# A change to a kernel

A Trainium2 kernel in raw Bass. Each change is traced through the code before it is run; then its result is given, and at the end why.

## The inputs

From the reference program:

~~~python
kernel_name = 'mk_decoder_preln_d1_seqx_r4_2eb16f'
~~~

The reference program's inputs, by name, type and shape:

~~~text
x: float32 [4, 512, 1024]
ctx_1024: float32 [4, 64, 256]
mask_SxS2_ff0: float32 [512, 64]
L0_attn_Wq: float32 [1024, 1024]
L0_attn_bq: float32 [1024]
L0_attn_Wk: float32 [512, 1024]
L0_attn_bk: float32 [512]
L0_attn_Wv: float32 [512, 1024]
L0_attn_bv: float32 [512]
L0_ffn_gate_q: int32 [3584, 1024]
L0_ffn_gate_absmax: float32 [57344]
L0_ffn_up_q: int32 [3584, 1024]
L0_ffn_up_absmax: float32 [57344]
L0_ffn_down_q: int32 [1024, 3584]
L0_ffn_down_absmax: float32 [57344]
~~~

## The kernel

This version passes the check below. Parts that the changes do not touch are left out, as marked.

~~~python
import math
import numpy as np
import concourse.bass as bass
from concourse import mybir
from contextlib import ExitStack
FP32 = mybir.dt.float32
FP16 = mybir.dt.float16
BF16 = mybir.dt.bfloat16
INT32 = mybir.dt.int32
ALU = mybir.AluOpType
ACT = mybir.ActivationFunctionType
AX_X = mybir.AxisListType.X
B, T, C = 4, 512, 1024
H, KV, D = 32, 16, 32
TC, KVX = 64, 8
M = 3584
P = 128
CT = C // P
QT = T // P
RT = B * QT
UNITS = KV // 4
PAIRS = 4
CHUNKS = 5
MC = M // P
GROUPS = MC // 2
HALF = 512
EPS = 1e-5
W_SCALE = 256.0
F_SCALE = 512.0
H_SCALE = 16.0
NEG = -1.0e30
SELF_SCALE = 1.0 / math.sqrt(H)
CROSS_SCALE = 1.0 / math.sqrt(D)
# ... lines 34 to 37 left out
def code_line(lo, hi):
    slope = np.float32(F_SCALE * (NF4[hi] - NF4[lo]) / (hi - lo))
    return float(slope), float(np.float32(F_SCALE * NF4[lo] - float(slope) * lo))
LOWER_LINES = [code_line(5, 6), code_line(3, 4), code_line(1, 2), code_line(0, 1)]
UPPER_LINES = [code_line(7, 8), code_line(9, 10), code_line(11, 12), code_line(13, 14), code_line(14, 15)]
LINES = [UPPER_LINES[0], UPPER_LINES[1], LOWER_LINES[0], LOWER_LINES[1],
         UPPER_LINES[2], LOWER_LINES[2], UPPER_LINES[3], LOWER_LINES[3], UPPER_LINES[4]]
USED_BY = [1, 3, 2, 4, 5, 6, 7, 8, 8]
NL = len(LINES)
LUT = 8
class Attention:
    def __init__(self, nc, ctx):
        def sb(name, shape, dt):
            return ctx.enter_context(nc.sbuf_tensor(name, shape, dt))
# ... lines 52 to 68 left out
def attention(nc, t, dram):
    with ExitStack() as ctx:
        def sb(name, shape, dt):
            return ctx.enter_context(nc.sbuf_tensor(name, shape, dt))
        def sem(name):
            return ctx.enter_context(nc.semaphore(name))
# ... lines 75 to 90 left out
        neg_max = sb("neg_max", [PAIRS * QT, 2, P], FP16)
        p32 = sb("p32", [P, 4, HALF], FP32)
        p_h = sb("p_h", [P, 2, CHUNKS, HALF], FP16)
        p_l = sb("p_l", [P, 2, CHUNKS, HALF], FP16)
        r_sum = sb("r_sum", [P, 2, 2 * QT], FP32)
        o32 = sb("o32", [P, 2, QT, 2, D], FP32)
        k_raw = sb("k_raw", [P, KVX, TC], FP32)
        v_raw = sb("v_raw", [P, KVX, D], FP32)
        s_top = sb("s_top", [P, 2, 8], FP32)
        s32 = p32[:, 0:2, :].rearrange("p s (a t) -> p s a t", t=TC)
        e32 = p32[:, 2:4, :]
        px_h, px_l = p_h[:, 0, 0:2, :], p_l[:, 0, 0:2, :]
        w_raw = x_sb[:, :, :].rearrange("p s (c n) -> p s c n", c=2)
        bank = [ctx.enter_context(nc.psum_tensor(f"bank{i}", [P, HALF], FP32)) for i in range(8)]
        LN_BANK, PROJ_BANK, T_BANK, MAX_BANK, O_BANK = 0, 2, 4, 6, 7
# ... lines 106 to 110 left out
        w_low = sem("w_low")
        row_loaded = [sem(f"row_loaded{i}") for i in range(2)]
        x_loaded = sem("x_loaded")
        ctx_loaded = sem("ctx_loaded")
        ctx_step = sem("ctx_step")
        ln_stat = sem("ln_stat")
        ln_rstd = sem("ln_rstd")
        ln_xn = sem("ln_xn")
        ln_turned = sem("ln_turned")
        ln_high = sem("ln_high")
        ln_low = sem("ln_low")
        proj_done = sem("proj_done")
        proj_out = sem("proj_out")
        proj_high = sem("proj_high")
        proj_low = sem("proj_low")
        rows_stacked = sem("rows_stacked")
        v_out = sem("v_out")
        v_high = sem("v_high")
        v_low = sem("v_low")
        scored = sem("scored")
        maxed = sem("maxed")
        rows_maxed = sem("rows_maxed")
        max_turned = sem("max_turned")
        max_out = sem("max_out")
        max_stacked = sem("max_stacked")
        t_scored = sem("t_scored")
        t_exp = sem("t_exp")
        p_high = sem("p_high")
        p_low = sem("p_low")
        p_low_v = sem("p_low_v")
        o_done = sem("o_done")
        o_recip = sem("o_recip")
        o_read = sem("o_read")
        o_added = sem("o_added")
        x_scored = sem("x_scored")
        x_masked = sem("x_masked")
        x_topped = sem("x_topped")
        x_shifted = sem("x_shifted")
        x_exp = sem("x_exp")
        x_turned = sem("x_turned")
        x_high = sem("x_high")
        x_low = sem("x_low")
        x_done = sem("x_done")
        x_recip = sem("x_recip")
        x_read = sem("x_read")
        x_added = sem("x_added")
        stored = sem("stored")
        dve_tick = sem("dve_tick")
        sp_tick = sem("sp_tick")
        pool_tick = sem("pool_tick")
        block = ctx.enter_context(nc.Block())
        STACKS = 3 * 3 * 4
        NP = UNITS * PAIRS
        NCH = NP * CHUNKS
        NX = QT * 4
        NW = UNITS * CT // 2
        LATE = NW - 4
        CUTS_BEFORE = (7, 9, 10)
        def ln_first(b, first):
            return 0 if first else 8 * b - 4
        def ln_cross(b, last):
            return 8 * b + (4 if last else 8)
        BY_VECTOR = (1, 3)
        def low_cut(b, n):
            pair, k = n // CHUNKS, n % CHUNKS
            by_vector = k in BY_VECTOR
            before = sum((kk in BY_VECTOR) == by_vector for kk in range(k + 1))
            each = len(BY_VECTOR) if by_vector else CHUNKS - len(BY_VECTOR)
            return (p_low_v if by_vector else p_low), each * (NP * b + pair) + before
        def score_parts(k):
            if k < 2:
                return [(0, k, 3, 512)]
            if k < 4:
                return [(0, k - 2, 0, 128), (128, k - 2, 2, 384)]
            return [(0, 0, 1, 256), (256, 1, 1, 256)]
        def t_parts(k):
            if k < 2:
                return [(0, k, 0)]
            if k < 4:
                return [(0, k - 2, 3), (128, k - 2, 1)]
            return [(0, 0, 2), (256, 1, 2)]
        def t_place(hh, kt, qt):
            if kt == 0:
                return hh, P * qt
            if kt == 1:
                return 2 + hh, P + P * (qt - 1)
            if kt == 2:
                return 4, 256 * hh + P * (qt - 2)
            return 2 + hh, 0
        @block.sync
        def _(sp):
            def held(ge_sem, value):
                sp.wait_ge(ge_sem, value)
                sp.sem_inc(sp_tick, 1)
            def load_row(b, i, at, first=False):
                src = dram["x"][bass.ds(b, 1), P * i:P * i + P, :].rearrange("b p c -> p (b c)")
                if not (first and i < 2):
                    held(ln_turned, 2 * at - 2)
                sp.dma_start(xn[:, i % 2, :], src).then_inc(row_loaded[i % 2], 16)
            def load_x(b, rt):
                src = dram["x"][bass.ds(b, 1), P * rt:P * rt + P, :].rearrange("b p c -> p (b c)")
                sp.dma_start(x_sb[:, rt, :], src).then_inc(x_loaded, 16)
            def load_w(n):
                g, c = n // 4, 2 * (n % 4)
                if n >= QT:
                    sp.wait_ge(w_low, n - QT + 1)
                sp.dma_start(w_raw[:, n % QT, :, :],
                             dram["w"][c:c + 2, :, HALF * g:HALF * g + HALF].rearrange("c p n -> p c n"))\
                    .then_inc(w_loaded[n % QT], 16)
            def stack_rows(b, g, kind):
                held(proj_low, 3 * (UNITS * b + g) + kind + 1)
                for j in range(4):
                    for r in range(3):
                        if kind == 0:
                            src = (nat_h, nat_h, nat_l)[r]
                            dst = t.k_rows[D * r:D * r + D, g % 2, j, :]
                        else:
                            src = (nat_h, nat_l, nat_h)[r]
                            dst = t.q_rows[D * r:D * r + D, g % 2, 2 * j + kind - 1, :]
                        sp.dma_start(dst, src[D * j:D * j + D, kind, :]).then_inc(rows_stacked, 16)
            def stack_max(b, g, half):
                held(max_out, 2 * (UNITS * b + g) + half + 1)
                sp.dma_start(t.q_rows[96:97, g % 2, PAIRS * half:PAIRS * (half + 1), :]
                             .rearrange("o s (q n) -> o (s q) n", n=P), neg_max[:, half, :])\
                    .then_inc(max_stacked, 16)
            def load_context(b):
                kT = dram["ctx_kT"][bass.ds(b, 1), :, :].rearrange("b d n -> d (b n)")
                v = dram["ctx_v"][bass.ds(b, 1), :, :].rearrange("b t n -> t (b n)")
                for r in range(4):
                    sp.dma_start(k_raw[D * r:D * r + D, :, :].rearrange("p g t -> p (g t)"), kT)\
                        .then_inc(ctx_loaded, 16)
                for j in range(2):
                    sp.dma_start(v_raw[TC * j:TC * j + TC, :, :].rearrange("p g d -> p (g d)"), v)\
                        .then_inc(ctx_loaded, 16)
            def store_x(b, rt):
                dst = dram["x2"][bass.ds(b, 1), P * rt:P * rt + P, :].rearrange("b p c -> p (b c)")
                held(x_added, NX * b + 4 * (rt + 1))
                sp.dma_start(dst, x_sb[:, rt, :]).then_inc(stored, 16)
                held(stored, 16 * (QT * b + rt + 1))
            def batch(b, last):
                for g in range(1, UNITS):
                    if g == UNITS - 1 and not last:
                        for i in range(2):
                            load_row(b + 1, i, ln_first(b + 1, False) + i)
                    stack_rows(b, g, 0)
                    stack_rows(b, g, 1)
                    stack_max(b, g - 1, 1)
                    stack_rows(b, g, 2)
                    stack_max(b, g, 0)
                if not last:
                    for i in range(2, 4):
                        load_row(b + 1, i, ln_first(b + 1, False) + i)
                stack_max(b, UNITS - 1, 1)
                for rt in range(QT):
                    if not last:
                        for kind in range(3 if rt == 0 else 0):
                            stack_rows(b + 1, 0, kind)
                        if rt == 1:
                            load_context(b + 1)
                        if rt == QT - 1:
                            stack_max(b + 1, 0, 0)
                    store_x(b, rt)
                    if not last:
                        load_x(b + 1, rt)
# ... lines 275 to 280 left out
                    load_row(0, 2 + n, 2 + n, True)
            sp.dma_start(t.bias_qk[:, :, :], dram["bias_qk"]).then_inc(small_loaded, 16)
            sp.dma_start(t.bias_v[:, :], dram["bias_v"].broadcast_to([P, KV * D])).then_inc(small_loaded, 16)
            sp.dma_start(t.mask[:, :, :], dram["mask"].rearrange("(r p) t -> p r t", p=P)).then_inc(small_loaded, 16)
            for n in range(4, LATE):
                load_w(n)
                if n == LATE - 2:
                    stack_rows(0, 0, 0)
            stack_rows(0, 0, 1)
            stack_rows(0, 0, 2)
            for n in range(LATE, NW):
                load_w(n)
            stack_max(0, 0, 0)
            load_context(0)
            held(w_low, NW)
            for rt in range(QT):
                load_x(0, rt)
            with sp.Fori(0, B - 1) as b:
                batch(b, False)
            batch(B - 1, True)
        @block.gpsimd
        def _(pool):
            def held(ge_sem, value):
                pool.wait_ge(ge_sem, value)
                pool.sem_inc(pool_tick, 1)
            def ln_root(at, s):
                held(ln_stat, 4 * at + 4)
                nc.gpsimd.tensor_tensor(rstd[:, s:s + 1], var_eps[:, s:s + 1], t.minus_half[:, :],
                                        ALU.pow).then_inc(ln_rstd, 1)
            def low_parts(b, n):
                held(p_high, NCH * b + n + 1)
                dst = (n // CHUNKS % 2, n % CHUNKS)
                nc.gpsimd.tensor_tensor(p_l[:, dst[0], dst[1], :], p32[:, n % 4, :], p_h[:, dst[0], dst[1], :],
                                        ALU.subtract).then_inc(p_low, 1)
            def add_pair(b, n):
                g, j = n // PAIRS, n % PAIRS
                if n == 0:
                    held(x_loaded, 16 * QT * (b + 1))
                held(o_read, NP * b + n + 1)
                cols = slice(D * (4 * g + j), D * (4 * g + j) + D)
                x = x_sb[:, :, :].rearrange("p q (two r) -> p q two r", two=2)[:, :, :, cols]
                nc.gpsimd.tensor_tensor(x, o32[:, n % 2, :, :, :], x, ALU.add).then_inc(o_added, 1)
            def shift(b, n):
                s = s32[:, n % 2, :, :]
                held(x_topped, NX * b + n + 1)
                nc.gpsimd.tensor_tensor(s, s, s_top[:, n % 2, :].unsqueeze(2).broadcast_to([P, 8, TC]), ALU.subtract)\
                    .then_inc(x_shifted, 1)
            def add_cross(b, n):
                held(x_read, NX * b + n + 1)
                cols = x_sb[:, n // 4, 8 * D * (n % 4):8 * D * (n % 4 + 1)]
                nc.gpsimd.tensor_tensor(cols, o32[:, n % 2, :, :, :].rearrange("p q a d -> p (q a d)"), cols, ALU.add)\
                    .then_inc(x_added, 1)
            def batch(b, last):
                for n in range(NP):
                    for k in range(CHUNKS):
                        if k not in BY_VECTOR:
                            low_parts(b, CHUNKS * n + k)
                    if not last:
                        for i in {PAIRS * (UNITS - 2) + 1: (0, 1), PAIRS * (UNITS - 1): (2,),
                                  PAIRS * (UNITS - 1) + 1: (3,)}.get(n, ()):
                            ln_root(ln_first(b + 1, False) + i, i % 2)
                    if n >= 1:
                        add_pair(b, n - 1)
                add_pair(b, NP - 1)
                ln_root(ln_cross(b, last), 0)
                ln_root(ln_cross(b, last) + 1, 1)
                for n in range(NX + 2):
                    if n in (2, 6):
                        ln_root(ln_cross(b, last) + 2 + n // 4, n // 4)
                    if n < NX:
                        shift(b, n)
                    if n >= 2:
                        add_cross(b, n - 2)
            nc.gpsimd.memset(t.minus_half[:], -0.5).then_inc(zeroed, 1)
            nc.gpsimd.memset(t.ident[:], 0.0).then_inc(zeroed, 1)
            pool.wait_ge(zeroed, 2)
            nc.gpsimd.affine_select(out=t.ident[:, :], in_=t.ident[:, :], compare_op=ALU.not_equal, fill=1.0, base=0,
                                    pattern=[[-1, P]], channel_multiplier=1).then_inc(selected, 1)
            for i in range(4):
                ln_root(i, i % 2)
            cleared = [t.ident_b, t.mask_qk, t.mask_kq, t.v_parts, t.kx_h, t.kx_l, t.vx_h, t.vx_l]
            for buf in cleared:
                nc.gpsimd.memset(buf[:], 0.0).then_inc(zeroed, 1)
            pool.wait_ge(zeroed, len(cleared) + 2)
            nc.gpsimd.affine_select(out=t.ident_b[:, :], in_=t.ident_b[:, :], compare_op=ALU.not_equal, fill=1.0,
                                    base=0, pattern=[[-1, P]], channel_multiplier=1).then_inc(selected, 1)
            nc.gpsimd.affine_select(out=t.mask_qk[:, :], in_=t.mask_qk[:, :], compare_op=ALU.is_ge, fill=NEG, base=0,
                                    pattern=[[-1, P]], channel_multiplier=1).then_inc(selected, 1)
            nc.gpsimd.affine_select(out=t.mask_kq[:, :], in_=t.mask_kq[:, :], compare_op=ALU.is_ge, fill=NEG, base=0,
                                    pattern=[[1, P]], channel_multiplier=-1).then_inc(selected, 1)
            nc.gpsimd.memset(t.v_parts[:, :, :, :, D:D + 1], 1.0).then_inc(selected, 1)
            pool.wait_ge(selected, 5)
            nc.gpsimd.memset(t.k_rows[96:97, :, :, :], 1.0).then_inc(selected, 1)
            for j in range(2):
                pool.wait_ge(selected, 6 + j)
                nc.gpsimd.memset(t.vx_h[TC * j:TC * j + TC, :, (D + 1) * j + D:(D + 1) * j + D + 1], 1.0)\
                    .then_inc(selected, 1)
            pool.wait_ge(selected, 8)
# ... lines 379 to 382 left out
        def _(pe):
            def ln_turn(at, i, first=False):
                pe.wait_ge(ln_xn, at + 1)
                for half in range(2):
                    if not (first and i == 0):
                        pe.wait_ge(ln_low, 2 * at + half - 1)
                    for c in range(4):
                        mm = nc.tensor.transpose(bank[LN_BANK + half][:, P * c:P * c + P],
                                                 xn[:, i % 2, P * (4 * half + c):P * (4 * half + c + 1)],
                                                 t.ident[:, :])
                    mm.then_inc(ln_turned, 1)
            def project(b, g, kind, pieces=range(4), first=False):
                dst = bank[PROJ_BANK + kind % 2]
                cols = slice(HALF * g + P * kind, HALF * g + P * kind + P)
                if 0 in pieces:
# ... lines 398 to 405 left out
                for piece in pieces:
                    if kind < 3:
                        for c in (2 * piece, 2 * piece + 1):
                            if first and kind == 0:
                                pe.wait_ge(w_low, piece + 1)
                            for m, (w, x) in enumerate(((t.w_h, xT_h), (t.w_h, xT_l), (t.w_l, xT_h))):
                                mm = nc.tensor.matmul(dst[:, :], w[:, c, cols], x[:, c, :],
                                                      start=(c == 0 and m == 0), stop=(c == CT - 1 and m == 2))
                    else:
                        rows = slice(P * piece, P * piece + P)
                        for c in range(CT):
                            for m, (w, x) in enumerate(((t.w_h, xT_h), (t.w_h, xT_l), (t.w_l, xT_h))):
                                mm = nc.tensor.matmul(dst[:, rows], x[:, c, rows], w[:, c, cols],
                                                      start=(c == 0 and m == 0), stop=(c == CT - 1 and m == 2))
                if 3 in pieces:
                    mm.then_inc(proj_done, 1)
            def score(b, n, banks=range(CHUNKS)):
                g, j = n // PAIRS, n % PAIRS
                if j == 0 and banks[0] == 0:
                    pe.wait_ge(rows_stacked, 16 * STACKS * (UNITS * b + g + 1))
                for k in banks:
                    m = CHUNKS * n + k
                    if m >= 2:
                        pe.wait_ge(maxed, NCH * b + m - 1)
                    for col, hh, qt, keys in score_parts(k):
                        nc.tensor.matmul(bank[LN_BANK + m % 2][:, col:col + keys],
                                         t.q_rows[0:96, g % 2, 2 * j + hh, P * qt:P * qt + P],
                                         t.k_rows[0:96, g % 2, j, 0:keys], start=True, stop=False)
                        mm = nc.tensor.matmul(bank[LN_BANK + m % 2][:, col + P * qt:col + P * qt + P],
                                              t.ident_b[:, :], t.mask_qk[:, :], start=False, stop=True)
                    mm.then_inc(scored, 1)
            def turn_max(b, g, half, at=MAX_BANK):
                pe.wait_ge(rows_maxed, 4 * (2 * (UNITS * b + g) + half + 1))
                nc.tensor.transpose(bank[at][0:PAIRS * QT, P * half:P * half + P],
                                    row_max[:, 2 * half:2 * half + 2, :, :].rearrange("p j a q -> p (j a q)"),
                                    t.ident[:, :]).then_inc(max_turned, 1)
            def t_score(b, n, banks):
                g, j = n // PAIRS, n % PAIRS
                if j % 2 == 0 and banks[0] == 0:
                    pe.wait_ge(max_stacked, 16 * (2 * (UNITS * b + g) + j // 2 + 1))
                for k in banks:
                    m = CHUNKS * n + k
                    if m >= 2:
                        pe.wait_ge(t_exp, NCH * b + m - 1)
                    for col, hh, kt in t_parts(k):
                        nc.tensor.matmul(bank[T_BANK + m % 2][:, col:col + T - P * kt],
                                         t.k_rows[0:97, g % 2, j, P * kt:P * kt + P],
                                         t.q_rows[0:97, g % 2, 2 * j + hh, P * kt:T], start=True, stop=False)
                        mm = nc.tensor.matmul(bank[T_BANK + m % 2][:, col:col + P],
                                              t.ident_b[:, :], t.mask_kq[:, :], start=False, stop=True)
                    mm.then_inc(t_scored, 1)
            def weigh(b, n):
                g, j = n // PAIRS, n % PAIRS
                if j == 0:
                    pe.wait_ge(v_low, UNITS * b + g + 1)
                for k in (CHUNKS - 2, CHUNKS - 1):
                    pe.wait_ge(*low_cut(b, CHUNKS * n + k))
                if n >= 1:
                    pe.wait_ge(o_read, NP * b + n)
                for qt in range(QT):
                    for hh in range(2):
                        col = (D + 1) * (2 * qt + hh)
                        for kt in range(qt + 1):
                            k, at = t_place(hh, kt, qt)
                            high = p_h[:, n % 2, k, at:at + P]
                            low = p_l[:, n % 2, k, at:at + P]
                            v = t.v_parts[:, g % 2, kt, j, :]
                            out = bank[O_BANK]
                            nc.tensor.matmul(out[:, col:col + D + 1], high, v[:, 0:D + 1],
                                             start=(kt == 0), stop=False)
                            nc.tensor.matmul(out[:, col:col + D], high, v[:, D + 1:2 * D + 1],
                                             start=False, stop=False)
                            mm = nc.tensor.matmul(out[:, col:col + D + 1], low, v[:, 0:D + 1],
                                                  start=False, stop=(kt == qt))
                mm.then_inc(o_done, 1)
            def x_score(b, n, last):
                rt = n // 4
                if n % 4 == 0:
                    pe.wait_ge(ln_low, 2 * (ln_cross(b, last) + rt + 1))
                if n == 0:
                    pe.wait_ge(ctx_step, 13 * (b + 1))
                if n >= 2:
                    pe.wait_ge(x_masked, NX * b + n - 1)
                for part in range(2):
                    g = 2 * (n % 4) + part
                    for i, (x, k) in enumerate(((x2T_h, t.kx_h), (x2T_l, t.kx_h), (x2T_h, t.kx_l))):
# ... lines 492 to 494 left out
            def x_weigh(b, n):
# ... lines 496 to 498 left out
                W = 2 * (D + 1)
# ... lines 500 to 505 left out
            def x_turn(b, n):
                pe.wait_ge(x_exp, NX * b + n + 1)
                for i in range(4):
                    mm = nc.tensor.transpose(bank[MAX_BANK][:, P * i:P * i + P], e32[:, n % 2, P * i:P * i + P],
                                             t.ident[:, :])
                mm.then_inc(x_turned, 1)
# ... lines 512 to 597 left out
        def _(act):
            def cut_w(n):
                act.wait_ge(w_loaded[n % QT], 16 * (n // QT + 1))
                g, c = n // 4, 2 * (n % 4)
                nc.scalar.activation(t.w_h[:, c:c + 2, HALF * g:HALF * g + HALF], w_raw[:, n % QT, :, :], ACT.Copy,
                                     scale=W_SCALE).then_inc(w_high, 1)
            def ln_high_parts(at, dst):
                for half in range(2):
                    act.wait_ge(ln_turned, 2 * at + half + 1)
                    nc.scalar.activation(dst[:, 4 * half:4 * half + 4, :],
                                         bank[LN_BANK + half][:, :].rearrange("p (c n) -> p c n", n=P), ACT.Copy)\
                        .then_inc(ln_high, 1)
            def first_high(b, i):
                ln_high_parts(ln_first(b, False) + i, xT_h[:, :, P * i:P * i + P])
# ... lines 612 to 624 left out
            def v_parts(b, g):
                act.wait_ge(v_out, UNITS * b + g + 1)
                nc.scalar.activation(t.v_parts[:, g % 2, :, :, 0:D], v32[:, :, :, :], ACT.Copy).then_inc(v_high, 1)
            def max_rows(b, g, half, first=False, at=MAX_BANK):
                n = 2 * (UNITS * b + g) + half
                act.wait_ge(max_turned, n + 1)
                if not first:
                    act.wait_ge(max_stacked, 16 * (n - 1))
                nc.scalar.activation(neg_max[:, half, :],
                                     bank[at][0:PAIRS * QT, P * half:P * half + P],
                                     ACT.Copy, scale=-1.0).then_inc(max_out, 1)
            def exps(b, n):
                act.wait_ge(t_scored, NCH * b + n + 1)
                if n >= 4:
                    act.wait_ge(*low_cut(b, n - 4))
                nc.scalar.activation(p32[:, n % 4, :], bank[T_BANK + n % 2][:, :], ACT.Exp, scale=SELF_SCALE)\
                    .then_inc(t_exp, 1)
            def high_parts(b, n):
                act.wait_ge(t_exp, NCH * b + n + 1)
                if n % CHUNKS == 0 and n >= 2 * CHUNKS:
                    act.wait_ge(o_done, NP * b + n // CHUNKS - 1)
                nc.scalar.activation(p_h[:, n // CHUNKS % 2, n % CHUNKS, :], p32[:, n % 4, :], ACT.Copy)\
                    .then_inc(p_high, 1)
            def x_exps(b, n):
                act.wait_ge(x_shifted, NX * b + n + 1)
                if n >= 2:
                    act.wait_ge(x_turned, NX * b + n - 1)
                nc.scalar.activation(e32[:, n % 2, :], s32[:, n % 2, :, :].rearrange("p a t -> p (a t)"), ACT.Exp)\
                    .then_inc(x_exp, 1)
            def x_high_parts(b, n):
                act.wait_ge(x_turned, NX * b + n + 1)
                if n >= 2:
                    act.wait_ge(x_done, NX * b + n - 1)
                nc.scalar.activation(px_h[:, n % 2, :], bank[MAX_BANK][:, :], ACT.Copy).then_inc(x_high, 1)
# ... lines 659 to 718 left out
        def _(dve):
            def cut_w(n):
                g, c = n // 4, 2 * (n % 4)
                cols = (slice(None), slice(c, c + 2), slice(HALF * g, HALF * g + HALF))
                dve.wait_ge(w_high, n + 1)
                nc.vector.scalar_tensor_tensor(t.w_l[cols], w_raw[:, n % QT, :, :], W_SCALE, t.w_h[cols],
                                               ALU.mult, ALU.subtract).then_inc(w_low, 1)
            def lay_context(b):
                dve.wait_ge(ctx_loaded, 16 * 6 * (b + 1))
# ... lines 728 to 738 left out
                for r in range(4):
                    rows, cols = slice(D * r, D * r + D), slice(TC * r, TC * r + TC)
                    nc.vector.tensor_tensor(t.kx_l[rows, :, cols], k_raw[rows, :, :], t.kx_h[rows, :, cols],
                                            ALU.subtract).then_inc(ctx_step, 1)
                for j in range(2):
                    rows, cols = slice(TC * j, TC * j + TC), slice((D + 1) * j, (D + 1) * j + D)
                    nc.vector.tensor_tensor(t.vx_l[rows, :, cols], v_raw[rows, :, :], t.vx_h[rows, :, cols],
                                            ALU.subtract).then_inc(ctx_step, 1)
            def ln_stats(at, s, row):
                for half in range(2):
                    nc.vector.bn_stats(stats[:, s, half, :], row[:, HALF * half:HALF * half + HALF])\
                        .then_inc(ln_stat, 1)
                dve.wait_ge(ln_stat, 4 * at + 2)
                dve.sem_inc(dve_tick, 1)
                nc.vector.bn_aggr(mean_var[:, s, :], stats[:, s, :, :]).then_inc(ln_stat, 1)
                dve.wait_ge(ln_stat, 4 * at + 3)
                nc.vector.tensor_scalar(var_eps[:, s:s + 1], mean_var[:, s, 1:2], EPS, None, ALU.add)\
                    .then_inc(ln_stat, 1)
            def ln_normal(at, s, row):
                dve.wait_ge(ln_rstd, at + 1)
                nc.vector.tensor_scalar(xn[:, s, :], row, mean_var[:, s, 0:1], rstd[:, s:s + 1],
                                        ALU.subtract, ALU.mult).then_inc(ln_xn, 1)
            def ln_low_parts(at, dst_h, dst_l):
                for half in range(2):
                    dve.wait_ge(ln_high, 2 * at + half + 1)
                    cols = (slice(None), slice(4 * half, 4 * half + 4), slice(None))
                    nc.vector.tensor_tensor(dst_l[cols], bank[LN_BANK + half][:, :].rearrange("p (c n) -> p c n", n=P),
                                            dst_h[cols], ALU.subtract).then_inc(ln_low, 1)
            def first_stats(b, i, first=False):
                dve.wait_ge(row_loaded[i % 2], 16 * (2 * b + i // 2 + 1))
                ln_stats(ln_first(b, first) + i, i % 2, xn[:, i % 2, :])
            def first_normal(b, i, first=False):
                ln_normal(ln_first(b, first) + i, i % 2, xn[:, i % 2, :])
            def first_low(b, i, first=False):
                cols = slice(P * i, P * i + P)
                ln_low_parts(ln_first(b, first) + i, xT_h[:, :, cols], xT_l[:, :, cols])
            def cross_normal(b, i, last):
                at = ln_cross(b, last) + i
                ln_stats(at, i % 2, x_sb[:, i, :])
                dve.wait_ge(ln_turned, 2 * at - 2)
                ln_normal(at, i % 2, x_sb[:, i, :])
            def cross_low(b, i, last):
                ln_low_parts(ln_cross(b, last) + i, x2T_h[:, i % 2, :, :], x2T_l[:, i % 2, :, :])
            def proj_low_parts(b, g, kind):
                dve.wait_ge(proj_high, 3 * (UNITS * b + g) + kind + 1)
                nc.vector.tensor_tensor(nat_l[:, kind, :], proj32[:, (3 * g + kind) % 2, :], nat_h[:, kind, :],
                                        ALU.subtract).then_inc(proj_low, 1)
            def v_biased(b, g):
                dve.wait_ge(proj_done, 4 * (UNITS * b + g + 1))
                bias = t.bias_v[:, P * g:P * g + P].unsqueeze(1).broadcast_to([P, QT, P])
                nc.vector.scalar_tensor_tensor(v32[:, :, :, :].rearrange("p q j d -> p q (j d)"),
                                               bank[PROJ_BANK + 1][:, :]
                                               .rearrange("p (q n) -> p q n", n=P),
                                               1.0 / W_SCALE, bias, ALU.mult, ALU.add).then_inc(v_out, 1)
            def v_low_parts(b, g):
                dve.wait_ge(v_high, UNITS * b + g + 1)
                nc.vector.tensor_tensor(t.v_parts[:, g % 2, :, :, D + 1:2 * D + 1], v32[:, :, :, :],
                                        t.v_parts[:, g % 2, :, :, 0:D], ALU.subtract).then_inc(v_low, 1)
            def low_parts(b, n, banks=BY_VECTOR):
                for k in banks:
                    m = CHUNKS * n + k
                    dve.wait_ge(p_high, NCH * b + m + 1)
                    nc.vector.tensor_tensor(p_l[:, n % 2, k, :], p32[:, m % 4, :], p_h[:, n % 2, k, :],
                                            ALU.subtract).then_inc(p_low_v, 1)
            def maxima(b, n, banks=range(CHUNKS)):
                for k in banks:
                    m = CHUNKS * n + k
                    dve.wait_ge(scored, NCH * b + m + 1)
                    nc.vector.reduce_max(block_max[:, n % PAIRS, k, :],
                                         bank[LN_BANK + m % 2][:, :].rearrange("p (a n) -> p a n", n=P), AX_X)\
                        .then_inc(maxed, 1)
            def row_maxima(b, g, half):
                dve.wait_ge(maxed, NCH * b + CHUNKS * (PAIRS * g + 2 * half + 2))
                rows, blocks = row_max[:, 2 * half:2 * half + 2, :, :], block_max[:, 2 * half:2 * half + 2, :, :]
                nc.vector.reduce_max(rows[:, :, :, 3], blocks[:, :, 0:2, :], AX_X).then_inc(rows_maxed, 1)
                nc.vector.reduce_max(rows[:, :, :, 2], blocks[:, :, 2:4, 1:4], AX_X).then_inc(rows_maxed, 1)
                nc.vector.tensor_copy(rows[:, :, :, 0], blocks[:, :, 2:4, 0]).then_inc(rows_maxed, 1)
                nc.vector.reduce_max(rows[:, :, :, 1],
                                     blocks[:, :, 4, :].rearrange("p j (a n) -> p j a n", n=2), AX_X)\
                    .then_inc(rows_maxed, 1)
            def pair_out(b, n):
                dve.wait_ge(o_done, NP * b + n + 1)
                out = bank[O_BANK][:, 0:(D + 1) * 2 * QT].rearrange("p (s d) -> p s d", d=D + 1)
                nc.vector.reciprocal(r_sum[:, n % 2, :], out[:, :, D]).then_inc(o_recip, 1)
                dve.wait_ge(o_recip, NP * b + n + 1)
                if n >= 2:
                    dve.wait_ge(o_added, NP * b + n - 1)
                nc.vector.tensor_tensor(o32[:, n % 2, :, :, :].rearrange("p q a d -> p (q a) d"), out[:, :, 0:D],
                                        r_sum[:, n % 2, :].unsqueeze(2).broadcast_to([P, 2 * QT, D]), ALU.mult)\
                    .then_inc(o_read, 1)
            def x_soft(b, n):
                s = s32[:, n % 2, :, :]
                dve.wait_ge(x_scored, NX * b + n + 1)
                if n >= 2:
                    dve.wait_ge(x_exp, NX * b + n - 1)
                nc.vector.tensor_tensor(s, bank[T_BANK + n % 2][:, :].rearrange("p (a t) -> p a t", t=TC),
                                        t.mask[:, n // 4, :].unsqueeze(1).broadcast_to([P, 8, TC]), ALU.add)\
                    .then_inc(x_masked, 1)
                dve.wait_ge(x_masked, NX * b + n + 1)
                nc.vector.reduce_max(s_top[:, n % 2, :], s, AX_X).then_inc(x_topped, 1)
            def x_low_parts(b, n):
                dve.wait_ge(x_high, NX * b + n + 1)
                nc.vector.tensor_tensor(px_l[:, n % 2, :], bank[MAX_BANK][:, :], px_h[:, n % 2, :],
                                        ALU.subtract).then_inc(x_low, 1)
            def x_out(b, n):
                dve.wait_ge(x_done, NX * b + n + 1)
                out = bank[O_BANK][:, 0:(D + 1) * 8].rearrange("p (s d) -> p s d", d=D + 1)
                nc.vector.reciprocal(r_sum[:, n % 2, :], out[:, :, D]).then_inc(x_recip, 1)
                dve.wait_ge(x_recip, NX * b + n + 1)
                if n >= 2:
                    dve.wait_ge(x_added, NX * b + n - 1)
                nc.vector.tensor_tensor(o32[:, n % 2, :, :, :].rearrange("p q a d -> p (q a) d"), out[:, :, 0:D],
                                        r_sum[:, n % 2, :].unsqueeze(2).broadcast_to([P, 8, D]), ALU.mult)\
                    .then_inc(x_read, 1)
            def unit(b, g, last):
                n, nn = PAIRS * g, PAIRS * (g + 1)
                if g == 1:
                    lay_context(b)
                more = g + 1 < UNITS
                turns = not more and not last
                early = g == UNITS - 2 and not last
                if turns:
                    first_low(b + 1, 0)
                    first_low(b + 1, 1)
                for j in range(2):
                    if more:
                        proj_low_parts(b, g + 1, j)
                    maxima(b, n + 2 + j, (0, 1, 2))
                    low_parts(b, n + j, (1,))
                    maxima(b, n + 2 + j, (3, 4))
                    low_parts(b, n + j, (3,))
                    if turns:
                        first_stats(b + 1, 2 + j)
                    if early:
                        first_stats(b + 1, j)
                row_maxima(b, g, 1)
                if turns:
                    first_normal(b + 1, 2)
                    first_normal(b + 1, 3)
                pair_out(b, n)
                if more:
                    proj_low_parts(b, g + 1, 2)
                if early:
                    first_normal(b + 1, 0)
                    first_normal(b + 1, 1)
                low_parts(b, n + 2)
                if more:
                    v_biased(b, g + 1)
                if turns:
                    first_low(b + 1, 2)
                pair_out(b, n + 1)
                if more:
                    maxima(b, nn, (0, 1))
                low_parts(b, n + 3, (1,))
                if more:
                    maxima(b, nn, (2, 3, 4))
                low_parts(b, n + 3, (3,))
                if turns:
                    first_low(b + 1, 3)
                pair_out(b, n + 2)
                if more:
                    maxima(b, nn + 1)
                    row_maxima(b, g + 1, 0)
                pair_out(b, n + 3)
                if more:
                    v_low_parts(b, g + 1)
            def tail(b, last):
                dve.wait_ge(o_added, NP * (b + 1))
                cross_normal(b, 0, last)
                cross_normal(b, 1, last)
                cross_low(b, 0, last)
                cross_low(b, 1, last)
                for n in range(NX + 2):
                    if n in (2, 6):
                        cross_normal(b, 2 + n // 4, last)
                    if n < NX:
                        x_soft(b, n)
                    if 1 <= n <= NX:
                        x_low_parts(b, n - 1)
                    if n >= 2:
                        x_out(b, n - 2)
                    if n in (3, 7):
                        cross_low(b, 2 + n // 4, last)
                    if n in (0, 2, 4) and not last:
                        proj_low_parts(b + 1, 0, n // 2)
                    if n == 8 and not last:
# ... lines 925 to 959 left out
def feed_forward(nc, dram):
    with ExitStack() as ctx:
        def sb(name, shape, dt):
            return ctx.enter_context(nc.sbuf_tensor(name, shape, dt))
        def sem(name):
            return ctx.enter_context(nc.semaphore(name))
        SLOTS = 4
        LEAD = 3
# ... lines 968 to 991 left out
        bank = [ctx.enter_context(nc.psum_tensor(f"f_bank{i}", [P, HALF], FP32)) for i in range(8)]
        GATE, UP, DOWN = 0, 2, 4
# ... lines 994 to 1020 left out
        NB = B
        NQ = 2 * NB
        ND = 2 * RT
        AHEAD = 4
        PER = 12
        FREE = 2
        def tile_of(k):
            if k < 0:
                return 0, (k + 4) // 2, k % 2
            if k < 4:
                return 1, k // 2, k % 2
            if k < 8:
                return (k - 4) // 2, 2, k % 2
            return 2, (k - 8) // 2, k % 2
        STEPS = [[0, 1], [2, 3], [4], [5], [6], [7], [8], [9], [10, 11]]
        FIRST_STEPS = [[0], [1], [2], [3], [4, 5], [6, 7], [8], [9], [10, 11]]
        def rows_of_step(q):
            return range(4 * (q + 2), 4 * (q + 3)) if q < 2 else ()
        def last_k(last):
            return 8 if last else PER
        def cut_with(k, last):
            if k >= last_k(last):
                return []
            return ([k - 1] if k % 4 else []) + ([k] if k % 4 == 3 else [])
        def weights(chunk, kind, half):
            cols = slice(HALF * half, HALF * half + HALF)
            if kind == 2:
                return dn_h[:, chunk % 2, cols], dn_l[:, chunk % 2, cols]
            return up_h[:, chunk % 2, kind, cols], up_l[:, chunk % 2, kind, cols]
        @block.sync
        def _(sp):
# ... lines 1052 to 1068 left out
            def group(i, last, first=False):
                for k in range(last_k(last)):
                    load(i, k, AHEAD + PER * i + k)
            for k in range(-4, 0):
                load(0, k, AHEAD + k)
                if k in (-3, -1):
                    for q in ((0,) if k == -3 else (1, 2, 3)):
                        sp.dma_start(y[:, 4 * q:4 * q + 4, :], dram["x2"][q, :, :].rearrange("(r p) c -> p r c", p=P))\
                            .then_inc(y_loaded[q], 16)
# ... lines 1078 to 1084 left out
            sp.wait_ge(stored, 16 * RT)
        @block.gpsimd
        def _(pool):
            nc.gpsimd.memset(ident[:, :], 0.0).then_inc(consts, 1)
            nc.gpsimd.memset(minus_half[:, :], -0.5).then_inc(consts, 1)
            nc.gpsimd.memset(zero[:, :], 0.0).then_inc(consts, 1)
            pool.wait_ge(consts, 3)
            nc.gpsimd.affine_select(out=ident[:, :], in_=ident[:, :], compare_op=ALU.not_equal, fill=1.0, base=0,
                                    pattern=[[-1, P]], channel_multiplier=1).then_inc(consts, 1)
            def held(ge_sem, value):
                pool.wait_ge(ge_sem, value)
                pool.sem_inc(pool_tick, 1)
            def scale(i, k):
                t, w = AHEAD + PER * i + k, w32[:, k % 2, :]
                held(scales_loaded[k % 2], 32 * (PER // 2 * i + (AHEAD + k) // 2 + 1))
                held(lut, LUT * (t + 1))
                nc.gpsimd.tensor_tensor(w, w, scales[:, k % 2, :], ALU.mult).then_inc(scaled, 1)
            def cut_low(i, k):
                w_h, w_l = weights(*tile_of(k))
                held(w_high, AHEAD + PER * i + k + 1)
                nc.gpsimd.tensor_tensor(w_l, w32[:, k % 2, :], w_h, ALU.subtract).then_inc(w_low, 1)
            def ln_root(r):
                s = slice(r % SLOTS, r % SLOTS + 1)
                pool.wait_ge(ln_stat, 4 * r + 4)
                nc.gpsimd.tensor_tensor(rstd[:, s], var_eps[:, s], minus_half[:, :], ALU.pow).then_inc(ln_rstd, 1)
                nc.gpsimd.tensor_tensor(neg_mean[:, s], zero[:, :], mean_var[:, r % SLOTS, 0:1], ALU.subtract)\
                    .then_inc(ln_rstd, 1)
                pool.wait_ge(ln_rstd, 3 * r + 2)
                nc.gpsimd.tensor_tensor(shift[:, s], neg_mean[:, s], rstd[:, s], ALU.mult).then_inc(ln_rstd, 1)
            def hidden_low(i, q):
                cols = slice(T * (q % NB), T * (q % NB) + T)
                held(h_high, NQ * i + q + 1)
                nc.gpsimd.tensor_tensor(hT_l[:, q // NB, cols], h32[:, q % 2, :], hT_h[:, q // NB, cols],
                                        ALU.subtract).then_inc(h_low, 1)
            def group(i, last, first=False):
                for q, ks in enumerate(FIRST_STEPS if first else STEPS):
                    early = first and q < NB
                    if q < NQ and not early:
# ... lines 1123 to 1145 left out
            def ln_turn(r):
                for half in range(2):
                    pe.wait_ge(ln_xn, 2 * r + half + 1)
                    if r >= 2:
                        pe.wait_ge(ln_low, 2 * (r - 2) + half + 1)
                    for c in range(4):
                        mm = nc.tensor.transpose(bank[DOWN + 2 * (r % 2) + half][:, P * c:P * c + P],
                                                 xn[:, half, P * c:P * c + P], ident[:, :])
                    mm.then_inc(ln_turned, 1)
# ... lines 1155 to 1199 left out
        def _(act):
            def draw_lines(i, k):
                t, slot = AHEAD + PER * i + k, k % 2
                act.wait_ge(codes_loaded[slot], 16 * (PER // 2 * i + (AHEAD + k) // 2 + 1))
                for m, (slope, intercept) in enumerate(LINES):
                    if k > -4:
                        act.wait_ge(lut, LUT * (t - 1) + USED_BY[m])
                    nc.scalar.activation(line[:, m, :], codes[:, slot, :], ACT.Copy, scale=slope, bias=intercept)\
                        .then_inc(lined, 1)
            def cut_high(i, k):
                act.wait_ge(scaled, AHEAD + PER * i + k + 1)
                nc.scalar.activation(weights(*tile_of(k))[0], w32[:, k % 2, :], ACT.Copy).then_inc(w_high, 1)
            def ln_normal(r, half):
                s = r % SLOTS
                if half == 0:
                    act.wait_ge(ln_rstd, 3 * r + 3)
                nc.scalar.activation(xn[:, half, :], y[:, r, HALF * half:HALF * half + HALF], ACT.Identity,
                                     bias=shift[:, s:s + 1], scale=rstd[:, s:s + 1])\
                    .then_inc(ln_xn, 1)
            def ln_rows(rows):
                for r in rows:
                    for half in range(2):
                        act.wait_ge(ln_turned, 2 * r + half + 1)
                        nc.scalar.activation(xT_h[:, 4 * half:4 * half + 4, P * r:P * r + P],
                                             bank[DOWN + 2 * (r % 2) + half][:, :].rearrange("p (c n) -> p c n", n=P),
                                             ACT.Copy).then_inc(ln_high, 1)
                        if r + 1 < RT:
                            ln_normal(r + 1, half)
            def gate_silu(i, q):
                act.wait_ge(gate_done, NQ * i + q + 1)
                act.wait_ge(h_low, FREE + NQ * i + q - 1)
                nc.scalar.activation(h32[:, q % 2, :], bank[GATE + q % 2][:, :], ACT.Silu, scale=1.0 / F_SCALE)\
                    .then_inc(silu_done, 1)
            def hidden_high(i, q):
                act.wait_ge(h_done, NQ * i + q + 1)
                nc.scalar.activation(hT_h[:, q // NB, T * (q % NB):T * (q % NB) + T], h32[:, q % 2, :],
                                     ACT.Copy).then_inc(h_high, 1)
            def group(i, last, first=False):
                for q, ks in enumerate(FIRST_STEPS if first else STEPS):
                    early = first and q < NB
                    if q < NQ and not early:
                        gate_silu(i, q)
                    for n, k in enumerate(ks):
                        if k + 1 < (last_k(last) if last else PER + 1):
                            draw_lines(i, k + 1)
                        if n == 0 and q < NQ and not early:
# ... lines 1246 to 1266 left out
        def _(dve):
            def look_up(i, k, steps=range(LUT)):
                t = AHEAD + PER * i + k
                for n in steps:
# ... lines 1271 to 1280 left out
                    elif n < 7:
                        op = nc.vector.tensor_tensor(line[:, n + 2, :], line[:, (1, 3)[n - 2] if n < 4 else n, :],
                                                     line[:, n + 2, :], (ALU.max, ALU.min)[n % 2])
                    else:
                        if k >= -2:
                            dve.wait_ge(w_low, t - 1)
# ... lines 1287 to 1300 left out
            def ln_rows(rows):
                for r in rows:
                    for half in range(2):
                        dve.wait_ge(ln_high, 2 * r + half + 1)
                        cols = (slice(None), slice(4 * half, 4 * half + 4), slice(P * r, P * r + P))
                        nc.vector.tensor_tensor(xT_l[cols], bank[DOWN + 2 * (r % 2) + half][:, :]
                                                .rearrange("p (c n) -> p c n", n=P), xT_h[cols], ALU.subtract)\
                            .then_inc(ln_low, 1)
                    if r + LEAD < RT:
                        ln_stats(r + LEAD)
            def hidden(i, q):
                dve.wait_ge(silu_done, NQ * i + q + 1)
                dve.wait_ge(up_done, NQ * i + q + 1)
                nc.vector.scalar_tensor_tensor(h32[:, q % 2, :], bank[UP + q % 2][:, :], H_SCALE / F_SCALE,
                                               h32[:, q % 2, :], ALU.mult, ALU.mult).then_inc(h_done, 1)
            def add_down(i, d):
                cols = y[:, d // 2, HALF * (d % 2):HALF * (d % 2) + HALF]
                dve.wait_ge(down_done, ND * i + d + 1)
                nc.vector.scalar_tensor_tensor(cols, bank[DOWN + d % 4][:, :], 1.0 / (H_SCALE * F_SCALE),
                                               cols, ALU.mult, ALU.add).then_inc(y_added, 1)
            def group(i, last, first=False):
                for q, ks in enumerate(FIRST_STEPS if first else STEPS):
                    if q == NQ:
                        for d in range(ND):
                            add_down(i, d)
                            if d < LUT * len(ks) and not last:
                                look_up(i, ks[d // LUT], (d % LUT,))
                        continue
# ... lines 1329 to 1346 left out
def decoder_layer(nc, dram):
    with ExitStack() as ctx:
        t = Attention(nc, ctx)
        attention(nc, t, dram)
    feed_forward(nc, dram)
def kernel(x, ctx_1024, mask_SxS2_ff0, L0_attn_Wq, L0_attn_bq, L0_attn_Wk, L0_attn_bk, L0_attn_Wv, L0_attn_bv,
# ... lines 1353 to 1355 left out
    def arr(a):
        return np.asarray(a)
# ... lines 1358 to 1364 left out
    def gate_codes(q):
        return arr(q).reshape(MC, P, CT, P).transpose(0, 3, 2, 1).reshape(MC, P, C)
    def gate_scales(s):
        return arr(s).reshape(MC, P, CT, 2).transpose(0, 3, 2, 1).reshape(MC, 2, C)
# ... lines 1369 to 1385 left out
    dram = {name: nc.dram_tensor("in_" + name, a.shape, mybir.dt.from_np(a.dtype), kind="ExternalInput").ap()
            for name, a in arrays.items()}
    dram["x2"] = nc.dram_tensor("x2", [B, T, C], FP32, kind="Internal").ap()
    dram["out"] = nc.dram_tensor("out", [B * T, C], FP32, kind="ExternalOutput").ap()
# ... lines 1390 to 1393 left out
~~~

## The check

Each version is built for the chip and then run in the instruction-level simulator with its race detector on. The run must end, and the outputs must be finite and agree with the reference within bounds. A version can fail by a data race, a semaphore race, a deadlock, NaN or inf, wrong values, a read of memory that it has not written, or a refusal by the build. The simulator fills memory that was never written with NaN and refuses most reads of bytes that still belong to an earlier tile. The race detector takes semaphore waits and drains, with what follows from them, as order. Queue order serves between TensorE's matmuls and transposes, except in the row-tile case below; on another engine it does not order a compute instruction's write after an earlier compute instruction's read, whatever the distance. It also counts as data races, when nothing orders them, two engines on one PSUM bank and 32-partition quadrant, reads included; two matmuls from different row tiles of one tiling mode into one bank and quadrant; and two Pool instructions in which different Q7 cores both read or both write the same 16 partitions, the cores being counted from each operand's start partition. A wait on an engine's compute instruction covers its earlier compute instructions. Most reads of SBUF or PSUM bytes last written under another tensor's name are refused, padding included.

## Change 1, to the kernel above

~~~diff
--- before.py
+++ after.py
@@ -137,7 +137,6 @@
         t_exp = sem("t_exp")
         p_high = sem("p_high")
         p_low = sem("p_low")
-        p_low_v = sem("p_low_v")
         o_done = sem("o_done")
         o_recip = sem("o_recip")
         o_read = sem("o_read")
@@ -170,13 +169,8 @@
             return 0 if first else 8 * b - 4
         def ln_cross(b, last):
             return 8 * b + (4 if last else 8)
-        BY_VECTOR = (1, 3)
         def low_cut(b, n):
-            pair, k = n // CHUNKS, n % CHUNKS
-            by_vector = k in BY_VECTOR
-            before = sum((kk in BY_VECTOR) == by_vector for kk in range(k + 1))
-            each = len(BY_VECTOR) if by_vector else CHUNKS - len(BY_VECTOR)
-            return (p_low_v if by_vector else p_low), each * (NP * b + pair) + before
+            return p_low, NCH * b + n + 1
         def score_parts(k):
             if k < 2:
                 return [(0, k, 3, 512)]
@@ -307,11 +301,6 @@
                 held(ln_stat, 4 * at + 4)
                 nc.gpsimd.tensor_tensor(rstd[:, s:s + 1], var_eps[:, s:s + 1], t.minus_half[:, :],
                                         ALU.pow).then_inc(ln_rstd, 1)
-            def low_parts(b, n):
-                held(p_high, NCH * b + n + 1)
-                dst = (n // CHUNKS % 2, n % CHUNKS)
-                nc.gpsimd.tensor_tensor(p_l[:, dst[0], dst[1], :], p32[:, n % 4, :], p_h[:, dst[0], dst[1], :],
-                                        ALU.subtract).then_inc(p_low, 1)
             def add_pair(b, n):
                 g, j = n // PAIRS, n % PAIRS
                 if n == 0:
@@ -332,9 +321,6 @@
                     .then_inc(x_added, 1)
             def batch(b, last):
                 for n in range(NP):
-                    for k in range(CHUNKS):
-                        if k not in BY_VECTOR:
-                            low_parts(b, CHUNKS * n + k)
                     if not last:
                         for i in {PAIRS * (UNITS - 2) + 1: (0, 1), PAIRS * (UNITS - 1): (2,),
                                   PAIRS * (UNITS - 1) + 1: (3,)}.get(n, ()):
@@ -458,8 +444,7 @@
                 g, j = n // PAIRS, n % PAIRS
                 if j == 0:
                     pe.wait_ge(v_low, UNITS * b + g + 1)
-                for k in (CHUNKS - 2, CHUNKS - 1):
-                    pe.wait_ge(*low_cut(b, CHUNKS * n + k))
+                pe.wait_ge(*low_cut(b, CHUNKS * n + CHUNKS - 1))
                 if n >= 1:
                     pe.wait_ge(o_read, NP * b + n)
                 for qt in range(QT):
@@ -794,12 +779,12 @@
                 dve.wait_ge(v_high, UNITS * b + g + 1)
                 nc.vector.tensor_tensor(t.v_parts[:, g % 2, :, :, D + 1:2 * D + 1], v32[:, :, :, :],
                                         t.v_parts[:, g % 2, :, :, 0:D], ALU.subtract).then_inc(v_low, 1)
-            def low_parts(b, n, banks=BY_VECTOR):
+            def low_parts(b, n, banks=range(CHUNKS)):
                 for k in banks:
                     m = CHUNKS * n + k
                     dve.wait_ge(p_high, NCH * b + m + 1)
                     nc.vector.tensor_tensor(p_l[:, n % 2, k, :], p32[:, m % 4, :], p_h[:, n % 2, k, :],
-                                            ALU.subtract).then_inc(p_low_v, 1)
+                                            ALU.subtract).then_inc(p_low, 1)
             def maxima(b, n, banks=range(CHUNKS)):
                 for k in banks:
                     m = CHUNKS * n + k
@@ -864,9 +849,9 @@
                     if more:
                         proj_low_parts(b, g + 1, j)
                     maxima(b, n + 2 + j, (0, 1, 2))
-                    low_parts(b, n + j, (1,))
+                    low_parts(b, n + j, (0, 1))
                     maxima(b, n + 2 + j, (3, 4))
-                    low_parts(b, n + j, (3,))
+                    low_parts(b, n + j, (2, 3, 4))
                     if turns:
                         first_stats(b + 1, 2 + j)
                     if early:
@@ -889,10 +874,10 @@
                 pair_out(b, n + 1)
                 if more:
                     maxima(b, nn, (0, 1))
-                low_parts(b, n + 3, (1,))
+                low_parts(b, n + 3, (0, 1))
                 if more:
                     maxima(b, nn, (2, 3, 4))
-                low_parts(b, n + 3, (3,))
+                low_parts(b, n + 3, (2, 3, 4))
                 if turns:
                     first_low(b + 1, 3)
                 pair_out(b, n + 2)
~~~

### Trace

1. The diff, in order.
- The semaphore `p_low_v` goes.
- `BY_VECTOR` goes, and `low_cut(b, n)` becomes `p_low, NCH*b + n + 1`.
- Pool's `low_parts` goes, with its `held(p_high, ...)`.
- Pool's `batch` loses its three calls per pair.
- `weigh` waits once, for chunk 4, instead of for chunks 3 and 4.
- Vector's `low_parts` defaults to all five chunks and increments `p_low`.
- In `unit`, `(1,)` becomes `(0, 1)` and `(3,)` becomes `(2, 3, 4)`, at two places each. The call for pair `n + 2` takes the new default.

2. Names. Printed users of `low_cut` are `exps` and `weigh`, both matching the new tuple. No printed line still names `BY_VECTOR` or `p_low_v`. The left-out lines cannot be checked.

3. Is `p_low` counted exactly?
- For g = 0, b = 0, Vector issues pair 0 chunks 0,1 then 2,3,4, giving values 1 to 5. Pair 1 gives 6 to 10, pair 2 gives 11 to 15 and pair 3 gives 16 to 20.
- For g = 2, pair 8 starts after 40 increments, and its chunk 4 is the 45th. `low_cut(0, 44)` asks for 45.
- The last chunk is m = 79 and asks for 80 = NCH. Batch b = 1 starts at 81.
- One engine increments, in chunk order, so no other increment can meet these waits. There is no semaphore race here.

4. Does the single wait in `weigh` cover all of `p_l`? For n = 15 it waits for p_low 80(b+1). That is Vector's increment after chunks 0..4, and a wait on an engine's compute instruction covers its earlier compute instructions. Each subtraction waited on `p_high`, so the `p_h` writes are covered too.

5. Is the p32 ring safe? `exps(b, m)` writes slot m % 4 after `low_cut(m - 4)`. For m = 4 it waits for p_low 1, the read of slot 0. For m = 44 it waits for 41, the read of m = 40. `high_parts` is ACT's own earlier reader of that slot, and the low part waited on its `p_high`. The slot is free through `p_low`.

6. Is `p_l` overwritten while PE reads it? Vector writes `p_l[:, n % 2, k]` for pair 2 after `p_high` 11. ACT made that increment after `o_done >= NP*b + 1`, so `weigh(0)` has ended. At n = 15, `high_parts` waited for o_done 14 in the batch, meaning pair 13 is complete. The chain through ACT closes it.

7. Crossing into the cross-attention phase.
- `x_soft(b, 0)` writes s32, which is p32 slots 0 and 1. Their last self-attention readers are m = 76 and 77, now on Vector itself. Queue order does not order that write after the reads.
- `weigh(15)` waited for p_low 80, and `pair_out(b, 15)` waits on its o_done before the tail, which returns the order to Vector.
- ACT's `x_exps` writes slots 2 and 3, last read at m = 78 and 79. It waits on `x_shifted`, Pool waited on `x_topped`, and Vector made that increment after its lows.
- `x_high_parts` writes `px_h`, covered by the same chain.

8. Crossing back. `low_parts(b+1, 0)` overwrites `px_l`, read by `x_weigh`. ACT's `high_parts` has no o_done wait for chunks below 10. Vector has run `x_out` for all 16 n, and each waits on `x_done`, so the new write follows those reads. For ACT's first exps over s32 and e32, Pool's removed lows had no part, since `exps` waits on `low_cut` only from chunk 4 on.

9. Pool without its lows. What else did they gate?
- `add_pair(n)` waits `o_read` itself, and for n = 0 also `x_loaded`.
- `ln_root` waits `ln_stat` 4*at + 4. Vector makes that after the `ln_normal` of at - 2, which read the same rstd slot, so overwriting it early is not possible.
- `shift` waits `x_topped`, and `add_cross` waits `x_read`.
- None leaned on `p_high`.

10. Can Pool and Vector block each other? At n = 9 Pool takes `ln_root` 0 and 1, then `add_pair(8)`. Vector in unit 2 does `first_stats` for both before `pair_out(8)`. `pair_out(8)` needs o_added 7, from `add_pair(6)`, already past. At n = 12 and 13 the roots need `first_stats` 2 and 3, made in unit 3's j loop. `pair_out(12)` needs `add_pair(10)`, issued at n = 11. No cycle.

11. Can the later lows stall ACT and PE for ever?
- In unit g, j = 0, the low of (n, 0) now stands behind `maxima(n+2, (0,1,2))`. `exps(n, 4)` needs it.
- `score` of those chunks needs only `maxed` and `rows_stacked`, plus PE's place in its queue. PE must therefore not put `t_score(n+1, 1)`, which waits on t_exp 5n+5, in front of `score(n+2, 0..2)`. Formerly the first forbidden one was chunk 2 of that pair.
- Similarly the low of (n, 2) stands behind `maxima(n+2, (3,4))`. `exps(n+1, 1)` needs it, where formerly `exps(n+1, 2)` was the first to need a low behind that point. The slack shrinks by one chunk.

12. The same question for the later calls. `low_parts(n+2)` follows `pair_out(n)` and `proj_low_parts(g+1, 2)`. `exps(n+2, 4)` needs low (n+2, 0), which Pool formerly gave. ACT must not place it before the `proj_high` of kind 2. Likewise low (n+3, 0) is behind `v_biased`, `pair_out(n+1)` and `maxima(nn, (0,1))`. PE's and ACT's unit orders are left out, so this cannot be closed either way. The new split (0,1) / (2,3,4) keeps each low at or before the place of the next old Vector low, except for chunk 4, which now follows chunk 3 directly. All cycles possible here turn on one chunk of slack.

13. Operands. Vector's subtraction reads fp32 p32 and fp16 p_h and writes fp16 p_l, all in SBUF from partition 0. Chunks 1 and 3 already had this form, and equal start quadrants avoid the hang that the Trainium skill describes on its VectorE page. Values are unchanged, since the same subtraction is done. Memory does not grow.

14. Weighing. Counts, buffer reuse and phase crossings close. The riskiest new access is Vector's write of `p_l` chunks 0, 2 and 4, closed by `dve.wait_ge(p_high, NCH * b + m + 1)` with ACT's `o_done` wait behind it. The remaining risk is a deadlock through unprinted PE or ACT order. No printed line shows such a cycle, so the forecast is a pass with that reserve.

Verdict before the run: it passes the check (chance of passing: 72 in 100).

### Result

The version failed with a data race.

~~~text
RaceCondition: Single-core race (core 0)
WRITE(o32) without proper synchronization with prior op READ(o32) which is Pool instruction #82, but this WRITE is only synchronized with Pool instructions through #81.
Prior Instruction I-1016 :  PL TensorTensor out=[dt.float32@x_sb_set+3584:[[4096, 128], [1, 256]]] in=[dt.float32@o32_set:[[512, 128], [1, 256]], dt.float32@x_sb_set+3584:[[4096, 128], [1, 256]]] op=AluOpType.add  update:S[x_added]++1
Current Instruction I-9307 : DVE TensorTensor wait:S[o_recip]>=R[DVE_tmp_9302] out=[dt.float32@o32_set:[[512, 128], [1, 256]]] in=[dt.float32@bank7_set:[[512, 128], [33, 8], [1, 32]], dt.float32@r_sum_set:[[16, 128], [1, 8], [0, 32]]] op=AluOpType.mult  update:S[o_read]++1
~~~

## Trying a fix

The current line is Vector's multiply into slot 0 of `o32` in `pair_out` of the next batch. The prior op, Pool #82, updates `x_added` and reads that slot: `x_sb` offset 3584 is row tile 3 (3072) plus 512, so n = 14 in `add_cross`. Vector's sync stops at Pool #81. `x_out(b, 15)` waited only for `NX * b + 14`, the add of n = 13, and `pair_out` has no Pool wait for n < 2. Formerly Pool's next-batch `low_parts` came after both last adds, and `weigh` waited for `p_low` before `o_done`. Removing Pool's `low_parts` cut that chain. Slot 1 has the same gap at n = 15. Vector needs `x_added` at `NX * (b + 1)`. One wait after the final `x_out` covers both slots and never asks for zero, unlike `NX * b` in `pair_out`.

~~~diff
--- before.py
+++ after.py
@@ -903,4 +903,7 @@
                     if n >= 2:
                         x_out(b, n - 2)
+                    if n == NX + 1:
+                        dve.wait_ge(x_added, NX * (b + 1))
+                        dve.sem_inc(dve_tick, 1)
                     if n in (3, 7):
                         cross_low(b, 2 + n // 4, last)
~~~

At n = 17 Vector has issued `x_out(b, 15)`, so Pool can finish both adds from `x_read` alone and the new wait cannot close a cycle. All 16 `x_added` increments of the batch are counted, and the next one follows a later `x_read`. `r_sum` and the output bank stay ordered through Vector's `p_low` and PE. `dve_tick` carries the wait before the loop edge. The remaining risk is another lost Pool order or a deadlock in left-out PE or ACT lines. Chance of passing: 80 in 100.

The patched version passed the check.

The run confirms that one Vector wait on `x_added` at `NX * (b + 1)` closes the reported race, which is on slot 0; the patched version was not run on a chip. The try was wrong that slot 1 has the same gap. Before `pair_out(b + 1, 1)` Vector runs `low_parts(b + 1, 2)`, which follows `t_score` of pair 2 and its wait for `max_stacked`. SP issues that `stack_max` copy after `store_x(b, 3)` has waited for `x_added` at `NX * (b + 1)`, so the add of n = 15 is already ordered. Slot 0 alone needs only `NX * b + 15`. It cures the fault and keeps the change whole. It gives up overlap, since Vector's work in the next loop trip now also waits for the last adds, and the last batch waits although nothing reuses `o32` there. `pair_out` was another place, with a later wait. The added `sem_inc` was not tested alone.

## Why change 1 failed

The check takes semaphore waits, with what follows from them, as order, and a wait on an engine's compute instruction covers its earlier compute instructions. So the old `p_low` wait also carried Pool's last cross adds, through PE's `o_done`, to Vector. Nothing but Pool's `p_low` increments protected slot 0: `pair_out` of pair 0 comes before the `low_parts` of pair 2, through which SP's `x_added` wait reaches Vector.

On a chip no printed wait holds Vector back either. The Trainium skill's architecture page calls unsynchronised concurrent access to the same memory a real hazard: a late Pool would add overwritten values.

The trace in hindsight. Step 9 failed. It asked of Pool "What else did they gate?" and examined only waits that Pool itself makes (`o_read`, `x_loaded`, `ln_stat`, `x_topped`, `x_read`). It never asked which engines had learned Pool's progress from the removed `p_low` increments.

Step 8, "Crossing back", visited `px_l`, `s32` and `e32` but not `o32`, which both phases write through slot `n % 2`.

Step 14's "Counts, buffer reuse and phase crossings close" is therefore false. It also took `p_l` as the riskiest access.

Steps 11 and 12 held a deadlock reserve. The patched version keeps every low part on Vector in the changed order and ends, so that reserve was no fault. The counts in steps 3, 5 and 10 recount correctly.

To carry over. When a change moves work off an engine, list every wait that the removed increments served and ask which earlier instructions of that engine it covered. Check above all double-buffered slots whose first uses skip their wait with `if n >= 2` while another phase used the same slots before.
